# A change to a kernel

A Trainium2 kernel in Tile for eight cores. Each change is traced through the code before it is run; then its result is given, and at the end why.

## The inputs

From the reference program:

~~~python
kernel_name = 'mk_xattn_ffn_d1_seqx_r2_817f7c'
~~~

The reference program's inputs, by name, type and shape, before any split over the cores:

~~~text
x: bfloat16 [4, 1024, 512]
ctx_1024: bfloat16 [4, 1024, 512]
L0_ffn_W_r: bfloat16 [512, 512]
L0_ffn_W_k: bfloat16 [512, 512]
L0_ffn_W_v: bfloat16 [512, 512]
L0_ffn_mu_r: bfloat16 [512]
L0_ffn_mu_k: bfloat16 [512]
~~~

## The kernel

This version passes the check below.

~~~python
import numpy as np
import ml_dtypes
from contextlib import ExitStack
import concourse.bass as bass
from concourse import mybir
from concourse.libnrt import PhysicalAddress, get_dma_mask_from_physical, logical_to_physical_core_id
F32 = mybir.dt.float32
BF = mybir.dt.bfloat16
I32 = mybir.dt.int32
A = mybir.AluOpType
AF = mybir.ActivationFunctionType
BIG = 1.0e30
LANES, W, LAG = 32, 32, 2
S = (1024 + LAG * (LANES - 1)) // 2
CH = 32
NCH = (S + CH - 1) // CH
PADR = 64
RT = 5
SL = (PADR + RT * 128) * W
EPS = 1e-5
NT = NCH * CH + 1
GR = 16
TLAG = 36
NE = 644
NC = 69
def input_shard_spec():
    return {
        "x": (("core_a", "core_b"), None, None),
        "ctx_1024": (("core_a", "core_b"), None, None),
    }
def dap(t, off, dims):
    a = t[:].flatten() if len(t.shape) > 1 else t[:]
    return bass.AP(a.tensor, a.offset + off, [list(q) for q in dims])
def start_table():
    tab = np.zeros((2, NC), np.int32)
    for e in range(NC):
        if e < 32:
            f, b = (0, e), (0, 0, 31 - e)
        elif e < 64:
            f, b = (0, e - 32), (0, 0, max(30 - (e - 32), 0))
        else:
            di, db = [(1, 0), (0, 1), (2, 0), (1, 1), (0, 2)][e - 64]
            f, b = (di, 31), (1, db, 31)
        tab[0, e] = (S - 1 - f[0]) * 1024 + f[1]
        loc = 31 - b[0]
        tab[1, e] = (S - 1 - b[1] - LAG * loc) * 1024 + b[2] + W * loc
    return tab
def kernel(tc, ins, outs):
    nc = tc.nc
    x, ctx = ins["x"], ins["ctx_1024"]
    wr, wk, wv = ins["L0_ffn_W_r"], ins["L0_ffn_W_k"], ins["L0_ffn_W_v"]
    mur, muk = ins["L0_ffn_mu_r"], ins["L0_ffn_mu_k"]
    out = outs[0]
    DVE = nc.vector
    eye = np.eye(128, dtype=np.float32)
    tab_perm = nc.inline_tensor(np.stack([eye, eye[:, ::-1]]).astype(ml_dtypes.bfloat16), name="tab_perm")
    tab_jf = nc.inline_tensor(np.ascontiguousarray(eye[:, ::-1]), name="tab_jf")
    tab_dir = nc.inline_tensor(np.stack([np.zeros((128, 1)), np.ones((128, 1))]).astype(np.float32), name="tab_dir")
    tab_col = nc.inline_tensor(np.broadcast_to(np.arange(513, dtype=np.float32), (128, 513)).copy(), name="tab_col")
    tab_row = nc.inline_tensor((639.0 - 2048.0 - np.arange(NE, dtype=np.float32)).reshape(1, NE), name="tab_row")
    tab_pos = nc.inline_tensor(np.broadcast_to(1.0 + 4.0 * np.arange(NT, dtype=np.float32), (LANES, NT)).copy(), name="tab_pos")
    tab_start = nc.inline_tensor(start_table(), name="tab_start")
    edge = np.zeros((LANES, 1), np.float32)
    edge[LANES - 1] = BIG
    tab_edge = nc.inline_tensor(edge, name="tab_edge")
    pid = nc.partition_id()
    d = pid % 2
    with ExitStack() as st:
        cp = st.enter_context(tc.sbuf_pool(name="const", bufs=1))
        dp = st.enter_context(tc.tile_pool(name="dram", bufs=1, space=bass.MemoryType.DRAM))
        ps = st.enter_context(tc.psum_pool(name="ps", bufs=2))
        pst = st.enter_context(tc.psum_pool(name="pst", bufs=2))
        wp = st.enter_context(tc.sbuf_pool(name="work", bufs=2))
        dst = ExitStack()
        dpp = dst.enter_context(tc.sbuf_pool(name="dpp", bufs=1))
        epst = cp.tile([128, 1], F32, name="epst")
        nc.vector.memset(epst[:], EPS)
        perm = cp.tile([128, 128], BF, name="perm")
        dirv = cp.tile([128, 1], F32, name="dirv")
        nc.gpsimd.dma_start(out=perm[:], in_=tab_perm[bass.ds(d, 1), :, :].rearrange("o p f -> (o p) f"))
        Dd = dp.tile([LANES, SL], F32, name="Dd")
        pads = dpp.tile([LANES, GR, W], F32, name="pads", tag="E21")
        nc.vector.memset(pads[:], BIG)
        for q in range(PADR * W // 512):
            nc.gpsimd.dma_start(out=dap(Dd, q * 512, [[SL, LANES], [1, 512]]), in_=pads[:].rearrange("p a b -> p (a b)"))
        xTh = dpp.tile([128, 4, 1024], BF, name="xTh")
        xTl = dpp.tile([128, 4, 1024], BF, name="xTl")
        cT = dpp.tile([128, 4, RT * 128], BF, name="cT")
        augx = dpp.tile([6, 1024], BF, name="augx")
        augc = dpp.tile([6, RT * 128], BF, name="augc")
        pos = dpp.tile([LANES, NT], F32, name="pos")
        nc.gpsimd.dma_start(out=pos[:], in_=tab_pos[:, :])
        def split3(src, cols, c0):
            h = wp.tile([128, 1], F32, name="sp_h")
            nc.gpsimd.tensor_copy(cols[:, c0:c0 + 1], src)
            nc.gpsimd.tensor_tensor(out=h[:], in0=src, in1=cols[:, c0:c0 + 1], op=A.subtract)
            nc.gpsimd.tensor_copy(cols[:, c0 + 1:c0 + 2], h[:])
            nc.gpsimd.tensor_tensor(out=cols[:, c0 + 2:c0 + 3], in0=h[:], in1=cols[:, c0 + 1:c0 + 2], op=A.subtract)
        def trans(dst_, src, pm):
            p = pst.tile([128, 512], BF, name="tp")
            for k in range(4):
                nc.tensor.transpose(p[:, k * 128:(k + 1) * 128], src[:, k * 128:(k + 1) * 128], pm[:])
            nc.scalar.copy(dst_, p[:].rearrange("p (k f) -> p k f", k=4))
        def tr_aug(dst_, cols, pm):
            p = pst.tile([128, 512], BF, name="tpa")
            nc.tensor.transpose(p[0:6, 0:128], cols[:, 0:6], pm[:])
            nc.scalar.copy(dst_, p[0:6, 0:128])
        def halfneg(src):
            hv = wp.tile([128, 1], F32, name="hv")
            nc.gpsimd.tensor_scalar(out=hv[:], in0=src, scalar1=-0.5, scalar2=None, op0=A.mult)
            return hv
        def ctile(t, q=None):
            ct = wp.tile([128, 512], BF, name="ct")
            off = t * 128 + d * (896 - 256 * t)
            (q or nc.sync).dma_start(out=ct[:], in_=ctx[0, bass.ds(off, 128), :])
            sq = wp.tile([128, 512], BF, name="junk")
            aa = wp.tile([128, 1], F32, name="caa")
            nc.scalar.activation(sq[:], ct[:], AF.Square, accum_out=aa[:])
            ha = halfneg(aa[:])
            cols = wp.tile([128, 6], BF, name="ccols")
            nc.gpsimd.memset(cols[:], 1.0)
            split3(ha[:], cols, 3)
            trans(cT[:, :, t * 128:(t + 1) * 128], ct, perm)
            tr_aug(augc[:, t * 128:(t + 1) * 128], cols, perm)
        def ln_stats(src, sfx, np_=128):
            bs = wp.tile([128, 6], F32, name="bs" + sfx)
            nc.vector.bn_stats(bs[0:np_, :], src)
            mv = wp.tile([128, 2], F32, name="mv" + sfx)
            nc.vector.bn_aggr(mv[0:np_, :], bs[0:np_, :])
            rs = wp.tile([128, 1], F32, name="rs" + sfx)
            nc.scalar.activation(rs[0:np_, :], mv[0:np_, 1:2], AF.Sqrt, bias=epst[0:np_, :])
            nc.vector.reciprocal(rs[0:np_, :], rs[0:np_, :])
            return mv, rs
        xin = [dpp.tile([128, 4, 512], BF, name=f"xin{i}", tag=f"wn{i}") for i in range(2)]
        xcols = dpp.tile([128, 8, 6], BF, name="xcols")
        nc.gpsimd.memset(xcols[:], 1.0)
        xmv = dpp.tile([128, 8, 2], F32, name="xmv")
        xrs = dpp.tile([128, 8], F32, name="xrs")
        keepx = {}
        def xload(t, q):
            off = t * 128 + d * (896 - 256 * t)
            q.dma_start(out=xin[t // 4][:, t % 4, :], in_=x[0, bass.ds(off, 128), :])
        sp = dpp.tile([128, 9, 3], BF, name="sp")
        caa = dpp.tile([128, 1], F32, name="caa0")
        def xA(t):
            bs = wp.tile([128, 6], F32, name="bsx")
            nc.vector.bn_stats(bs[:], xin[t // 4][:, t % 4, :])
            nc.vector.bn_aggr(xmv[:, t, :], bs[:])
        def xR(b):
            nc.scalar.activation(xrs[:, b:b + 4], xmv[:, b:b + 4, 1], AF.Sqrt, bias=epst[:])
            nc.vector.reciprocal(xrs[:, b:b + 4], xrs[:, b:b + 4])
        scr = dpp.tile([128, NT * 33], F32, name="scr", tag="Tb")
        def xB(t):
            xn = scr[:, t * 512:(t + 1) * 512]
            nc.vector.tensor_scalar(out=xn, in0=xin[t // 4][:, t % 4, :], scalar1=xmv[:, t, 0:1], scalar2=xrs[:, t:t + 1], op0=A.subtract, op1=A.mult)
            xh = wp.tile([128, 512], BF, name="xh")
            nc.scalar.copy(xh[:], xn)
            xl = wp.tile([128, 512], BF, name="xl")
            nc.gpsimd.tensor_tensor(out=xl[:], in0=xn, in1=xh[:], op=A.subtract)
            keepx[t] = (xh, xl)
        def xH(t):
            trans(xTh[:, :, t * 128:(t + 1) * 128], keepx[t][0], perm)
        def xL(t):
            p = pst.tile([128, 512], BF, name="tp")
            for k in range(4):
                nc.tensor.transpose(p[:, k * 128:(k + 1) * 128], keepx[t][1][:, k * 128:(k + 1) * 128], perm[:])
            o = xTl[:, :, t * 128:(t + 1) * 128]
            i = p[:].rearrange("p (k f) -> p k f", k=4)
            if t < 4:
                nc.vector.tensor_copy(o, i)
            else:
                nc.scalar.copy(o, i)
        def xsplit(b, eng, withc):
            n = 5 if withc else 4
            hb = dpp.tile([128, 5], F32, name=f"hb{b}")
            h1 = dpp.tile([128, 5], F32, name=f"hc{b}")
            if withc:
                eng.tensor_scalar(out=hb[:, 4:5], in0=caa[:], scalar1=-0.5, scalar2=None, op0=A.mult)
            eng.tensor_tensor(out=hb[:, 0:4], in0=xmv[:, b:b + 4, 1], in1=xrs[:, b:b + 4], op=A.mult)
            yield
            eng.tensor_tensor(out=hb[:, 0:4], in0=hb[:, 0:4], in1=xrs[:, b:b + 4], op=A.mult)
            yield
            eng.tensor_scalar(out=hb[:, 0:4], in0=hb[:, 0:4], scalar1=-256.0, scalar2=None, op0=A.mult)
            yield
            v = sp[:, b:b + n, :] if b == 0 else sp[:, 5:9, :]
            eng.tensor_copy(v[:, :, 0], hb[:, 0:n])
            yield
            eng.tensor_tensor(out=h1[:, 0:n], in0=hb[:, 0:n], in1=v[:, :, 0], op=A.subtract)
            yield
            eng.tensor_copy(v[:, :, 1], h1[:, 0:n])
            yield
            eng.tensor_tensor(out=v[:, :, 2], in0=h1[:, 0:n], in1=v[:, :, 1], op=A.subtract)
            yield
            eng.tensor_copy(xcols[:, b:b + 4, 0:3], v[:, 0:4, :])
            if withc:
                eng.tensor_copy(ccol[:, 3:6], sp[:, 4, :])
            p = pst.tile([128, 512], BF, name="tpa")
            for q in range(4):
                nc.tensor.transpose(p[0:6, q * 128:(q + 1) * 128], xcols[:, b + q, :], perm[:])
            nc.scalar.copy(augx[:, b * 128:(b + 4) * 128], p[0:6, :])
            if withc:
                tr_aug(augc[:, 0:128], ccol, perm)
        ccol = dpp.tile([128, 6], BF, name="ccol")
        nc.gpsimd.memset(ccol[:], 1.0)
        def ctile0():
            ct = wp.tile([128, 512], BF, name="ct")
            off = d * 896
            nc.scalar.dma_start(out=ct[:], in_=ctx[0, bass.ds(off, 128), :])
            return ct
        def ctile0b(ct):
            sq = wp.tile([128, 512], BF, name="junk")
            nc.scalar.activation(sq[:], ct[:], AF.Square, accum_out=caa[:])
            trans(cT[:, :, 0:128], ct, perm)
        def dtile(r, c0, ncol):
            p = ps.tile([128, 512], F32, name="pd")
            rr = slice(r * 128, (r + 1) * 128)
            cc = slice(c0, c0 + ncol)
            for k in range(4):
                nc.tensor.matmul(p[:, 0:ncol], cT[:, k, rr], xTh[:, k, cc], start=(k == 0), stop=False)
                nc.tensor.matmul(p[:, 0:ncol], cT[:, k, rr], xTl[:, k, cc], start=False, stop=False)
            nc.tensor.matmul(p[:, 0:ncol], augc[:, rr], augx[:, cc], start=False, stop=True)
            d2 = wp.tile([128, 512], F32, name="d2")
            nc.scalar.activation(d2[:, 0:ncol], p[:, 0:ncol], AF.Relu, scale=-2.0)
            nc.scalar.activation(d2[:, 0:ncol], d2[:, 0:ncol], AF.Sqrt)
            nc.sync.dma_start(
                out=dap(Dd, (c0 // W) * SL + (PADR + r * 128) * W, [[W, 128], [SL, ncol // W], [1, W]]),
                in_=d2[:, 0:ncol].rearrange("p (l c) -> p l c", c=W))
        P33 = 33
        Dt = [dpp.tile([LANES, CH, P33], F32, name=f"Dt{i}") for i in range(2)]
        for t_ in Dt:
            nc.gpsimd.memset(t_[:, :, 0:1], 0.0)
            nc.gpsimd.memset(t_[0:1, :, 0:1], BIG)
        Rt = [dpp.tile([LANES, CH, P33], F32, name=f"Rt{i}") for i in range(2)]
        Mt = [dpp.tile([LANES, CH, P33], F32, name=f"Mt{i}") for i in range(2)]
        nc.gpsimd.memset(Mt[0][:, 0:2, 0:1], BIG)
        Rm = dpp.tile([LANES, P33], F32, name="Rm")
        nc.gpsimd.memset(Rm[:], BIG)
        nc.gpsimd.memset(Rm[0:1, 0:1], 0.0)
        E1 = [dpp.tile([LANES, GR, W], F32, name=f"E1{i}") for i in range(2)]
        E2 = [dpp.tile([LANES, GR, W], F32, name=f"E2{i}") for i in range(2)]
        Bt = [dpp.tile([LANES, GR, W], F32, name=f"Bt{i}") for i in range(3)]
        tiny = cp.tile([LANES, 1], F32, name="tiny")
        nc.gpsimd.memset(tiny[:], 1.0e-35)
        ka1 = cp.tile([LANES, 1], F32, name="ka1")
        nc.gpsimd.memset(ka1[:], -2047.5)
        khf = cp.tile([LANES, 1], F32, name="khf")
        nc.gpsimd.memset(khf[:], 0.5)
        def loadD(k, s0=0, n=CH):
            nc.sync.dma_start(
                out=Dt[k % 2][:, s0:s0 + n, 1:33],
                in_=dap(Dd, (k * CH + s0 + PADR) * W, [[SL - LAG * W, LANES], [W, n], [1, W]]))
        def Rrow(t, a, b):
            if t < 0:
                return Rm[:, a:b]
            return Rt[(t // CH) % 2][:, t % CH, a:b]
        def Mrow(t, a, b):
            return Mt[(t // CH) % 2][:, t % CH, a:b]
        def xD(q):
            dtile(0, q * 128, 128)
            loadD(0, q * 8, 8)
        mask = [31] + list(range(31))
        where = {}
        bend = []
        nt = [0]
        groups = [(q, GR) for q in range(0, 512, GR)] + [(q, 8) for q in range(512, 528, 8)]
        ng = [0]
        def bulk(t0, n):
            g = ng[0]
            ng[0] += 1
            if t0 >= 496 and not bend:
                bend.append(dpp.tile([LANES, 64, W], F32, name="bend", tag="xTh"))
            b = bend[0][:, t0 - 496:t0 - 496 + n, :] if t0 >= 496 else Bt[g % 3][:, 0:n, :]
            for q in range(n):
                where[t0 + q] = b[:, q, :]
            k, o = t0 // CH, t0 % CH
            e1, e2 = E1[g % 2], E2[g % 2]
            R, M = Rt[k % 2], Mt[k % 2]
            a = 0
            if o == 0:
                nc.gpsimd.tensor_tensor(out=e1[:, 0, :], in0=Rrow(t0 - 1, 1, 33), in1=Rrow(t0 - 1, 0, 32), op=A.subtract)
                a = 1
            nc.gpsimd.tensor_tensor(out=e1[:, a:n, :], in0=R[:, o - 1 + a:o - 1 + n, 1:33], in1=R[:, o - 1 + a:o - 1 + n, 0:32], op=A.subtract)
            nc.gpsimd.tensor_tensor(out=e2[:, 0:n, :], in0=R[:, o:o + n, 0:32], in1=M[:, o:o + n, 1:33], op=A.subtract)
            nc.scalar.activation(e1[:, 0:n, :], e1[:, 0:n, :], AF.Sign, bias=tiny[:])
            nc.scalar.activation(e1[:, 0:n, :], e1[:, 0:n, :], AF.Identity, scale=-2048.5, bias=ka1[:])
            nc.scalar.activation(e2[:, 0:n, :], e2[:, 0:n, :], AF.Sign, bias=tiny[:])
            nc.scalar.activation(e2[:, 0:n, :], e2[:, 0:n, :], AF.Identity, scale=0.5, bias=khf[:])
            nc.gpsimd.tensor_tensor(out=e2[:, 0:n, :], in0=e2[:, 0:n, :], in1=e1[:, 0:n, :], op=A.mult)
            pa = pos[:, t0 + 1:t0 + 1 + n]
            pb = bass.AP(pa.tensor, pa.offset, [list(q) for q in pa.ap] + [[0, W]])
            nc.gpsimd.tensor_tensor(out=b, in0=e2[:, 0:n, :], in1=pb, op=A.add)
        def bulk_dve(t0, n, et, h):
            k, o = t0 // CH, t0 % CH
            e1, e2 = et[:, h:h + 8, :], et[:, h + 32:h + 40, :]
            R, M = Rt[k % 2], Mt[k % 2]
            b = bend[0][:, t0 - 496:t0 - 496 + n, :]
            for q in range(n):
                where[t0 + q] = b[:, q, :]
            V = nc.vector
            V.tensor_tensor(out=e1[:, 0:n, :], in0=R[:, o - 1:o - 1 + n, 0:32], in1=R[:, o - 1:o - 1 + n, 1:33], op=A.is_le)
            yield
            V.tensor_tensor(out=e2[:, 0:n, :], in0=M[:, o:o + n, 1:33], in1=R[:, o:o + n, 0:32], op=A.is_le)
            yield
            V.tensor_scalar(out=e1[:, 0:n, :], in0=e1[:, 0:n, :], scalar1=-4097.0, scalar2=1.0, op0=A.mult, op1=A.add)
            yield
            V.tensor_tensor(out=e2[:, 0:n, :], in0=e2[:, 0:n, :], in1=e1[:, 0:n, :], op=A.mult)
            yield
            pa = pos[:, t0 + 1:t0 + 1 + n]
            pb = bass.AP(pa.tensor, pa.offset, [list(q) for q in pa.ap] + [[0, W]])
            V.tensor_tensor(out=b, in0=e2[:, 0:n, :], in1=pb, op=A.add)
            yield
        def tmax(t):
            nc.vector.tensor_tensor(out=Tb[:, t + 1, 1:33], in0=Tb[:, t, 0:32], in1=where[t], op=A.max)
        wt, mix = {}, {}
        def wprep(nm, w_, m_):
            wn = dpp.tile([128, 4, 512], BF, name="wn", tag="wn1" if nm == "r" else "wn0")
            nc.sync.dma_start(out=wn[:], in_=w_[:, :].rearrange("(n p) c -> p n c", p=128))
            w1 = cp.tile([128, 4, 512], BF, name="w1" + nm)
            if m_ is not None:
                mb_ = cp.tile([128, 4], BF, name="mub" + nm)
                nc.sync.dma_start(out=mb_[:], in_=m_[:].rearrange("(k p) -> p k", p=128))
                mf = cp.tile([128, 4], F32, name="muf" + nm)
                nc.gpsimd.tensor_copy(mf[:], mb_[:])
                mn = cp.tile([128, 4], F32, name="mun" + nm)
                nc.gpsimd.tensor_scalar(out=mn[:], in0=mf[:], scalar1=-1.0, scalar2=1.0, op0=A.mult, op1=A.add)
                mix[nm] = (mf, mn)
            if nm == "k":
                wt["ka"] = wa = cp.tile([128, 4, 512], BF, name="wka")
                wt["kb"] = wb = cp.tile([128, 4, 512], BF, name="wkb")
            for k in range(4):
                p = pst.tile([128, 512], BF, name="tp")
                for n in range(4):
                    nc.tensor.transpose(p[:, n * 128:(n + 1) * 128], wn[:, n, k * 128:(k + 1) * 128], ident[:])
                nc.scalar.copy(w1[:, k, :], p[:])
                if nm == "k":
                    nc.scalar.activation(wa[:, k, :], p[:], AF.Identity, scale=mf[:, k:k + 1])
                    nc.scalar.activation(wb[:, k, :], p[:], AF.Identity, scale=mn[:, k:k + 1])
            wt[nm] = w1
        with tc.manual_schedule(engines={e_.engine for e_ in (nc.vector, nc.sync, nc.scalar, nc.gpsimd, nc.tensor)}):
            dum = cp.tile([128, 1], F32, name="dum")
            nc.scalar.activation(dum[:], epst[:], AF.Sqrt)
            ct0 = ctile0()
            for q in range(8):
                xload(q, nc.sync)
            for q in range(4):
                xA(q)
            ctile0b(ct0)
            xR(0)
            g = xsplit(0, nc.vector, True)
            next(g)
            xB(0)
            next(g)
            next(g)
            next(g)
            xB(1)
            next(g)
            next(g)
            next(g)
            xH(0)
            next(g, None)
            xB(2)
            xL(0)
            xH(1)
            dtile(0, 0, 128)
            xB(3)
            xL(1)
            xH(2)
            dtile(0, 128, 128)
            loadD(0, 0, 8)
            xA(4)
            xL(2)
            xH(3)
            dtile(0, 256, 128)
            loadD(0, 8, 8)
            xA(5)
            xL(3)
            xA(6)
            xA(7)
            dtile(0, 384, 128)
            loadD(0, 16, 8)
            xR(4)
            loadD(0, 24, 8)
            g = xsplit(4, nc.vector, False)
            for t in range(4, 8):
                next(g)
                if t > 5:
                    xH(t - 2)
                    xL(t - 2)
                xB(t)
                if t > 5:
                    next(g)
            next(g)
            next(g, None)
            for t in range(4, 8):
                if t > 5:
                    xH(t)
                    xL(t)
                dtile(0, t * 128, 128)
                if t > 4:
                    loadD(1, (t - 5) * 8, 8)
            loadD(1, 24, 8)
            Tb = dpp.tile([LANES, NT, P33], I32, name="Tb", tag="Tb")
            nc.gpsimd.tensor_scalar(out=Tb[:, :, 0], in0=pos[:], scalar1=-1.0, scalar2=None, op0=A.add)
            nc.gpsimd.memset(Tb[:, 0, 1:33], 0)
            ev = cp.tile([1, NE], I32, name="ev")
            nc.gpsimd.memset(ev[:], 0)
            tot = cp.tile([LANES, NC], F32, name="tot")
            nc.gpsimd.memset(tot[:], -3.0e38)
            mx = cp.tile([LANES, 32], F32, name="mx")
            nc.gpsimd.memset(mx[:], 0.0)
            me = cp.tile([LANES, 32], F32, name="me")
            nc.gpsimd.memset(me[:], 0.0)
        with tc.manual_schedule(engines={nc.vector.engine, nc.sync.engine}):
            for t in range(S):
                k = t // CH
                if t % CH == 4 and k >= 1 and k + 1 < NCH:
                    loadD(k + 1)
                    if k % 4 == 1 and k // 4 + 1 < RT:
                        r = k // 4 + 1
                        ctile(r)
                        dtile(r, 0, 512)
                        if r < 4:
                            dtile(r, 512, 512)
                if t == 64:
                    ident = cp.tile([128, 128], BF, name="ident")
                    nc.sync.dma_start(out=ident[:], in_=tab_perm[0, :, :])
                    jf = cp.tile([128, 128], F32, name="jf")
                    nc.sync.dma_start(out=jf[:], in_=tab_jf[:, :])
                    nc.sync.dma_start(out=dirv[:], in_=tab_dir[bass.ds(d, 1), :, :].rearrange("o p f -> (o p) f"))
                    edg = cp.tile([LANES, 1], F32, name="edg")
                    nc.sync.dma_start(out=edg[:], in_=tab_edge[:, :])
                    stt = cp.tile([1, NC], I32, name="stt")
                    nc.sync.dma_start(out=stt[:], in_=tab_start[bass.ds(d, 1), :])
                    rowc = cp.tile([1, NE], F32, name="rowc")
                    nc.sync.dma_start(out=rowc[:], in_=tab_row[:, :])
                    col = cp.tile([128, 513], F32, name="col")
                    nc.sync.dma_start(out=col[:], in_=tab_col[:, :])
                if t == 160:
                    wprep("k", wk, muk)
                if t == 224:
                    wprep("r", wr, mur)
                if t == 288:
                    wprep("v", wv, None)
                if t == 352:
                    cN = cp.tile([128, 8, 512], BF, name="cN")
                    nc.sync.dma_start(out=cN[:], in_=ctx[0, :, :].rearrange("(n p) c -> p n c", p=128))
                    xm = cp.tile([128, 4, 512], BF, name="xm")
                    nc.sync.dma_start(out=xm[:], in_=x[0, bass.ds(d * 512, 512), :].rearrange("(n p) c -> p n c", p=128))
                    xhalo = cp.tile([1, 512], BF, name="xhalo")
                    nc.sync.dma_start(out=xhalo[:], in_=x[0, bass.ds(d * 511, 1), :])
                nc.vector.tensor_tensor(out=Mrow(t, 1, 33), in0=Rrow(t - 1, 0, 32), in1=Rrow(t - 1, 1, 33), op=A.min)
                if t >= 1 and t + 1 < S:
                    nc.vector.stream_shuffle(Mrow(t + 1, 0, 1), Rrow(t - 1, 32, 33), mask)
                if t >= S - 20 and nt[0] < t - 17:
                    tmax(nt[0])
                    nt[0] += 1
                nc.vector.tensor_tensor_scan(Rrow(t, 0, 33), Mrow(t, 0, 33), Dt[k % 2][:, t % CH, :], BIG, A.min, A.add)
                if nt[0] <= t - (TLAG if t < S - 20 else 16):
                    tmax(nt[0])
                    nt[0] += 1
                for g0, gn in groups:
                    if g0 + gn - 1 == t:
                        bulk(g0, gn)
            pay = cp.tile([LANES, 34], F32, name="pay")
            nc.vector.tensor_copy(pay[:, 33:34], Rrow(S - 3, 32, 33))
            nc.vector.tensor_copy(pay[:, 32:33], Rrow(S - 2, 32, 33))
            nc.vector.tensor_copy(pay[:, 0:32], Rrow(S - 1, 1, 33))
            pe = cp.tile([LANES, 8, 34], F32, name="pe")
            with tc.collective(replica_groups=[list(range(8))], shared_outs=[pe[:]], sems=1) as cc:
                (rs_,) = cc.sems
                cc.remote_dma_broadcast_einops(pe[:], pay[:], remote_sem=rs_, repeat="R p f -> S p R f")
                cc.wait_inc(rs_, 16, acquire=[pe[:]])
            vp = (nc.vector.partition_id() // 2) * 2
            et = dpp.tile([LANES, 64, W], F32, name="et", tag="xTl")
            pr0 = cp.tile([LANES, 2, 34], F32, name="pr0")
            xr_ = cp.tile([LANES, 34], F32, name="xr_")
            yr_ = cp.tile([LANES, 3], F32, name="yr_")
            mi = cp.tile([LANES, 8], mybir.dt.uint32, name="mi")
            met = cp.tile([LANES, 32], F32, name="met")
            mxt = cp.tile([LANES, 32], F32, name="mxt")
            mx2 = cp.tile([1, 8], F32, name="mx2")
            mi2 = cp.tile([1, 8], mybir.dt.uint32, name="mi2")
            mie = cp.tile([1, 32], I32, name="mie")
            mil = cp.tile([1, 1], I32, name="mil")
            def rev(ap, n):
                return bass.AP(ap.tensor, ap.offset + n - 1, [list(ap.ap[0]), [-1, n]])
            def meet():
                f = pr0[:, 0, :]
                def neg(o, a_, b_):
                    nc.vector.scalar_tensor_tensor(out=o, in0=a_, scalar=-1.0, in1=b_, op0=A.mult, op1=A.subtract)
                yield nc.vector.tensor_copy(pr0[:], pe[:, bass.ds(vp, 2), :])
                yield nc.vector.stream_shuffle(xr_[:], pr0[:, 1, :], [31 - q for q in range(32)])
                nc.vector.stream_shuffle(yr_[:], pr0[:, 1, 31:34], [max(30 - q, 0) for q in range(32)])
                yield neg(tot[:, 0:32], f[:, 0:32], rev(xr_[:, 0:32], 32))
                nc.vector.tensor_scalar(out=yr_[:], in0=yr_[:], scalar1=edg[:], scalar2=None, op0=A.add)
                yield neg(tot[:, 32:63], f[:, 0:31], rev(xr_[:, 0:31], 31))
                neg(tot[:, 64:65], f[:, 32:33], yr_[:, 0:1])
                yield neg(tot[:, 65:66], f[:, 31:32], yr_[:, 1:2])
                neg(tot[:, 66:67], f[:, 33:34], yr_[:, 0:1])
                yield neg(tot[:, 67:68], f[:, 32:33], yr_[:, 1:2])
                yield neg(tot[:, 68:69], f[:, 31:32], yr_[:, 2:3])
                yield nc.vector.max(mx[:, 0:8], tot[:])
                yield nc.vector.max_index(mi[:], mx[:, 0:8], tot[:])
                nc.vector.transpose(mxt[:], mx[:])
                yield nc.vector.tensor_copy(me[:, 0:1], mi[:, 0:1])
                yield nc.vector.max(mx2[:], mxt[0:1, :])
                yield nc.vector.transpose(met[:], me[:])
                yield nc.vector.max_index(mi2[:], mx2[:], mxt[0:1, :])
                yield nc.vector.tensor_copy(mie[:], met[0:1, :])
                yield nc.vector.tensor_copy(mil[:], mi2[:, 0:1])
            def rows_to(n, last):
                for _ in range(n):
                    if nt[0] < last:
                        tmax(nt[0])
                        nt[0] += 1
            ba, bb, mt = bulk_dve(528, 8, et, 0), bulk_dve(536, S - 536, et, 8), meet()
            for g_ in (ba, ba, bb, ba, bb, ba, bb):
                next(g_)
            rows_to(1, 528)
            next(ba)
            rows_to(1, 528)
            for _ in bb:
                rows_to(2, 536)
            rows_to(2, 536)
            while nt[0] < S:
                rows_to(1, S)
                next(mt, None)
            for _ in mt:
                pass
        eng = nc.sync
        sg1 = 1 - (eng.partition_id() % 2) * 2
        WHY = "the backtrack only visits cells of the table and stops when the row turns negative"
        with tc.tile_critical(name="walk"):
            ri, rj, rv, rt, rx, rs0 = [eng.alloc_register(n) for n in ("wi", "wj", "wv", "wt", "wx", "ws")]
            def alu(o, x_, y_, op):
                eng.reg_alu(o, x_, y_, op)
            def idx(rg, lo, hi):
                return nc.s_assert_within(eng.snap(rg, donate=True), lo, hi, skip_runtime_bounds_check_because=WHY)
            l0 = eng.value_load(mil[0:1, 0:1], min_val=0, max_val=LANES - 1)
            e0 = eng.value_load(mie[0:1, bass.ds(l0, 1)], min_val=0, max_val=NC - 1)
            eng.reg_load(rv, stt[0:1, bass.ds(e0, 1)])
            alu(ri, rv, 10, A.logical_shift_right)
            alu(rt, ri, 1024, A.mult)
            alu(rj, rv, rt, A.subtract)
            eng.reg_mov(rv, sg1 * l0)
            alu(rt, rv, LAG, A.mult)
            alu(ri, ri, rt, A.subtract)
            alu(rt, rv, W, A.mult)
            alu(rj, rj, rt, A.add)
            alu(rt, rj, ri, A.subtract)
            alu(rt, rt, 2048, A.add)
            alu(rt, rt, 2, A.mult)
            eng.reg_mov(rs0, 639)
            alu(rs0, rs0, ri, A.subtract)
            eng.store(ev[0:1, bass.ds(idx(rs0, 0, NE - 1), 1)], rt)
            def hop(lane, ra, rb):
                alu(ra, ri, 33, A.mult)
                alu(ra, ra, rj, A.add)
                alu(ra, ra, (LAG * lane + 1) * 33 + 1 - W * lane, A.add)
                eng.reg_load(rv, Tb[:].rearrange("p a b -> p (a b)")[lane:lane + 1, bass.ds(idx(ra, 0, NT * 33 - 1), 1)])
                alu(rx, rv, 2, A.logical_shift_right)
                alu(rt, rx, LAG * lane + 1, A.subtract)
                alu(rj, rj, ri, A.subtract)
                alu(rj, rj, rt, A.add)
                alu(rx, rx, 4, A.mult)
                alu(rx, rv, rx, A.subtract)
                alu(rv, rx, 1, A.logical_shift_right)
                alu(ri, rt, rv, A.subtract)
                alu(rt, rv, 2, A.mult)
                alu(rx, rx, rt, A.subtract)
                alu(rj, rj, rx, A.subtract)
                alu(rt, rj, ri, A.subtract)
                alu(rt, rt, 2048, A.add)
                alu(rt, rt, 2, A.mult)
                alu(rt, rt, rv, A.add)
                alu(rb, rx, ri, A.subtract)
                alu(rb, rb, 639, A.add)
                eng.store(ev[0:1, bass.ds(idx(rb, 0, NE - 1), 1)], rt)
            def rjge(v):
                return eng.snap(rj, donate=True) >= v
            for grp in range(LANES // 8 - 1, -1, -1):
                with eng.If_cmp(rj, grp * 8 * W, "IS_GE"):
                    for lane in range(grp * 8 + 7, grp * 8 - 1, -1):
                        regs = [eng.alloc_register(f"w{c}{lane}") for c in "abcd"]
                        with eng.If_cmp(rj, lane * W, "IS_GE"):
                            hop(lane, *regs[0:2])
                            with eng.While(lambda: rjge(lane * W)):
                                hop(lane, *regs[2:4])
                        for r_ in regs:
                            eng.free_register(r_)
        dst.close()
        lp = st.enter_context(tc.sbuf_pool(name="late", bufs=1))
        late = tc.manual_schedule(engines={e_.engine for e_ in (nc.vector, nc.scalar, nc.gpsimd, nc.tensor)})
        late.__enter__()
        evu = lp.tile([1, NE], I32, name="evu")
        nc.vector.tensor_scalar(out=evu[:], in0=ev[:], scalar1=1, scalar2=None, op0=A.bitwise_and)
        evk = lp.tile([1, NE], I32, name="evk")
        nc.vector.tensor_scalar(out=evk[:], in0=ev[:], scalar1=1, scalar2=None, op0=A.logical_shift_right)
        U = lp.tile([1, NE], F32, name="Uf")
        nc.gpsimd.tensor_copy(U[:], evu[:])
        Kf = lp.tile([1, NE], F32, name="Kf")
        nc.vector.tensor_copy(Kf[:], evk[:])
        keep = lp.tile([1, NE], F32, name="keep")
        nc.vector.tensor_scalar(out=keep[:], in0=Kf[:], scalar1=0.0, scalar2=None, op0=A.is_equal)
        fill = lp.tile([1, NE], F32, name="fill")
        nc.vector.tensor_tensor_scan(fill[:], keep[:], Kf[:], 0.0, A.mult, A.add)
        unc = lp.tile([1, NE], F32, name="unc")
        nc.vector.tensor_scalar(out=unc[:], in0=fill[:], scalar1=0.0, scalar2=4097.0, op0=A.is_equal, op1=A.mult)
        ES = lp.tile([1, 2, NE], F32, name="ES")
        nc.vector.tensor_tensor(out=ES[:, 0, :], in0=fill[:], in1=rowc[:], op=A.add)
        nc.vector.scalar_tensor_tensor(out=ES[:, 1, 0:640], in0=ES[:, 0, 1:641], scalar=1.0, in1=U[:, 1:641], op0=A.add, op1=A.subtract)
        nc.vector.tensor_tensor(out=ES[:, 1, 0:640], in0=ES[:, 1, 0:640], in1=unc[:, 0:640], op=A.add)
        one = lp.tile([1, 1], F32, name="one")
        nc.gpsimd.memset(one[:], 1.0)
        pm = ps.tile([128, 512], F32, name="pm", tag="pd")
        for a in range(2):
            for n in range(5):
                nc.tensor.matmul(pm[:, a * 5 + n:a * 5 + n + 1], ES[0:1, a, n * 128:(n + 1) * 128], one[:], start=True, stop=True)
        warm = pst.tile([128, 512], F32, name="warm", tag="tpa")
        def keep_clock(n):
            for q in range(n):
                nc.tensor.matmul(warm[:], ident[:], cN[:, q, :], start=True, stop=True)
        keep_clock(7)
        mine = lp.tile([128, 10], F32, name="mine")
        nc.vector.tensor_copy(mine[:], pm[:, 0:10])
        every = lp.tile([128, 8, 10], F32, name="every")
        with tc.collective(replica_groups=[list(range(8))], shared_outs=[every[:]], sems=1) as cc:
            (rs2,) = cc.sems
            cc.remote_dma_broadcast_einops(every[:], mine[:], remote_sem=rs2, repeat="R p f -> S p R f")
            cc.wait_inc(rs2, 16, acquire=[every[:]])
        pr = lp.tile([128, 2, 10], F32, name="pr")
        pb = (nc.vector.partition_id() // 2) * 2
        nc.vector.tensor_copy(pr[:], every[:, bass.ds(pb, 2), :])
        jp = pst.tile([128, 512], F32, name="jp", tag="tp")
        nc.tensor.matmul(jp[:, 0:10], jf[:], pr[:, 0, :], start=True, stop=True)
        keep_clock(2)
        L0 = lp.tile([128, 2, 8], F32, name="L0")
        L1 = lp.tile([128, 2, 8], F32, name="L1")
        nc.vector.memset(L0[:, 0, 5:8], 9000.0)
        nc.vector.memset(L0[:, 1, 5:8], -9000.0)
        nc.vector.memset(L1[:, 0, 0:3], 9000.0)
        nc.vector.memset(L1[:, 1, 0:3], -9000.0)
        nc.vector.tensor_scalar(out=L1[:, :, 3:8], in0=pr[:, 1, :].rearrange("p (a n) -> p a n", a=2), scalar1=-1.0, scalar2=1023.0, op0=A.mult, op1=A.add)
        nc.vector.tensor_copy(L0[:, 0, 0:5], rev(jp[:, 5:10], 5))
        nc.vector.tensor_copy(L0[:, 1, 0:5], rev(jp[:, 0:5], 5))
        LH = lp.tile([128, 2, 8], F32, name="LH")
        nc.vector.tensor_tensor(out=LH[:, 0, :], in0=L0[:, 0, :], in1=L1[:, 0, :], op=A.min)
        nc.vector.tensor_tensor(out=LH[:, 1, :], in0=L0[:, 1, :], in1=L1[:, 1, :], op=A.max)
        shv = lp.tile([128, 1], F32, name="shv")
        nc.vector.tensor_scalar(out=shv[:], in0=dirv[:], scalar1=512.0, scalar2=-1.0, op0=A.mult, op1=A.add)
        LHc = lp.tile([128, 2, 8], F32, name="LHc")
        nc.vector.tensor_scalar(out=LHc[:], in0=LH[:], scalar1=shv[:], scalar2=None, op0=A.subtract)
        half = lp.tile([128, 8], F32, name="half")
        nc.vector.tensor_tensor(out=half[:], in0=LH[:, 1, :], in1=LH[:, 0, :], op=A.subtract)
        nc.vector.tensor_scalar(out=half[:], in0=half[:], scalar1=0.5, scalar2=None, op0=A.mult)
        nmid = lp.tile([128, 8], F32, name="nmid")
        nc.vector.tensor_tensor(out=nmid[:], in0=LH[:, 1, :], in1=LH[:, 0, :], op=A.add)
        nc.vector.tensor_scalar(out=nmid[:], in0=nmid[:], scalar1=-0.5, scalar2=shv[:], op0=A.mult, op1=A.add)
        Sel = lp.tile([128, 8, 513], BF, name="Sel")
        x1 = lp.tile([128, 4, 512], F32, name="x1")
        hT = lp.tile([128, 4, 513], BF, name="hT")
        kaT = lp.tile([128, 4, 512], BF, name="kaT")
        oo = lp.tile([128, 4, 512], BF, name="oo")
        eo = [lp.tile([128, 8, 512], BF, name=f"eo{m}") for m in range(4)]
        ap_ = {m: ps.tile([128, 512], F32, name="at", tag="pd" if m % 2 == 0 else "pd2") for m in (1, 2, 3, 0)}
        gp = lp.tile([128, 513], F32, name="selg7")
        nc.gpsimd.tensor_scalar(out=gp[:], in0=col[:], scalar1=LHc[:, 0, 7:8], scalar2=LHc[:, 1, 7:8], op0=A.max, op1=A.min)
        g0 = lp.tile([128, 513], F32, name="selg0")
        nc.vector.tensor_scalar(out=g0[:], in0=col[:], scalar1=LHc[:, 0, 0:1], scalar2=LHc[:, 1, 0:1], op0=A.max, op1=A.min)
        nc.vector.tensor_tensor(out=Sel[:, 0, :], in0=g0[:], in1=col[:], op=A.is_equal)
        def att_x(m):
            nc.tensor.matmul(ap_[m][:], ident[:], xm[:, m, :], start=True, stop=False)
        def att_n(m, n):
            nc.tensor.matmul(ap_[m][:], Sel[:, n, 1 + m * 128:1 + (m + 1) * 128], cN[:, n, :], start=False, stop=(n == 7))
        for m in (1, 2, 3, 0):
            att_x(m)
        for n in range(8):
            if n == 7:
                nc.vector.tensor_tensor(out=Sel[:, n, :], in0=gp[:], in1=col[:], op=A.is_equal)
            elif n > 0:
                g = lp.tile([128, 513], F32, name=f"selg{1 + n % 3}", tag=f"selg{1 + n % 3}")
                nc.scalar.activation(g[:], col[:], AF.Abs, bias=nmid[:, n:n + 1])
                nc.vector.tensor_scalar(out=Sel[:, n, :], in0=g[:], scalar1=half[:, n:n + 1], scalar2=None, op0=A.is_le)
            att_n(1, n)
            att_n(2, n)
        for n in range(8):
            att_n(3, n)
        bsl = {m: lp.tile([128, 6], F32, name=f"bsl{m}") for m in range(4)}
        mvl = {m: lp.tile([128, 2], F32, name=f"mvl{m}") for m in range(4)}
        rsl = {m: lp.tile([128, 1], F32, name=f"rsl{m}") for m in range(4)}
        nml = {m: lp.tile([128, 1], F32, name=f"nml{m}") for m in range(4)}
        hhl = {}
        def bn(m):
            nc.vector.bn_stats(bsl[m][:], ap_[m][:])
            nc.vector.bn_aggr(mvl[m][:], bsl[m][:])
            nc.scalar.activation(rsl[m][:], mvl[m][:, 1:2], AF.Sqrt, bias=epst[:])
        def rc(m):
            rc_v(m)
            rc_a(m)
        def rc_v(m):
            nc.vector.reciprocal(rsl[m][:], rsl[m][:])
            nc.vector.scalar_tensor_tensor(out=nml[m][:], in0=mvl[m][:, 0:1], scalar=-1.0, in1=rsl[m][:], op0=A.mult, op1=A.mult)
        def rc_a(m):
            hhl[m] = lp.tile([128, 512], BF, name=f"hhl{m}")
            nc.scalar.activation(hhl[m][:], ap_[m][:], AF.Identity, bias=nml[m][:], scale=rsl[m][:])
        def tp(m):
            q = pst.tile([128, 512], BF, name="tp")
            for k in range(4):
                nc.tensor.transpose(q[:, k * 128:(k + 1) * 128], hhl[m][:, k * 128:(k + 1) * 128], ident[:])
            nc.vector.tensor_copy(hT[:, :, 1 + m * 128:1 + (m + 1) * 128], q[:].rearrange("p (k f) -> p k f", k=4))
        def xc(m):
            nc.scalar.copy(x1[:, m, :], ap_[m][:])
        hal = lp.tile([128, 4], BF, name="hal")
        hev = lp.tile([128, 8, 4], BF, name="hev")
        def halo_send():
            nc.vector.tensor_copy(hal[:], hT[:, :, 512])
            with tc.collective(replica_groups=[list(range(8))], shared_outs=[hev[:]], sems=1) as cc:
                cc.remote_dma_broadcast_einops(hev[:], hal[:], remote_sem=cc.sems[0], repeat="R p f -> S p R f")
                cc.wait_inc(cc.sems[0], 16, acquire=[hev[:]])
        def halo_use():
            nc.vector.tensor_scalar(out=hT[:, :, 0], in0=hev[:, bass.ds(pb, 1), :].rearrange("p a f -> p (a f)"),
                                    scalar1=dirv[:], scalar2=None, op0=A.mult)
        rx = lp.tile([128, 4, 512], BF, name="rx")
        kx = lp.tile([128, 4, 256], BF, name="kx")
        tms = {}
        def mix_a(key, nm, t0, ks=range(4)):
            for k in ks:
                tms[key, k] = lp.tile([128, 256], F32, name=f"tm{key}{k}")
                if k < 2:
                    nc.scalar.activation(tms[key, k][:], hT[:, k, 1 + t0:257 + t0], AF.Identity, scale=mix[nm][0][:, k:k + 1])
                else:
                    nc.gpsimd.tensor_scalar(out=tms[key, k][:], in0=hT[:, k, 1 + t0:257 + t0], scalar1=mix[nm][0][:, k:k + 1], scalar2=None, op0=A.mult)
        def mix_b(key, nm, t0, dst_, ks=range(4)):
            for k in ks:
                nc.vector.scalar_tensor_tensor(out=dst_[:, k, :], in0=hT[:, k, t0:256 + t0], scalar=mix[nm][1][:, k:k + 1], in1=tms[key, k][:], op0=A.mult, op1=A.add)
        def ffn_k(hv, dd):
            t0 = hv * 256
            p = (pst.tile([128, 512], F32, name="pk", tag="tpa") if dd % 2 else ps.tile([128, 512], F32, name="pd")) if hv else ps.tile([128, 512], F32, name="pd")
            ds_ = slice(dd * 128, (dd + 1) * 128)
            for k in range(4):
                if hv == 1:
                    nc.tensor.matmul(p[:, 0:256], wt["ka"][:, k, ds_], hT[:, k, 1 + t0:257 + t0], start=(k == 0), stop=False)
                    nc.tensor.matmul(p[:, 0:256], wt["kb"][:, k, ds_], hT[:, k, t0:256 + t0], start=False, stop=(k == 3))
                else:
                    nc.tensor.matmul(p[:, 0:256], wt["k"][:, k, ds_], kx[:, k, :], start=(k == 0), stop=(k == 3))
            rl = wp.tile([128, 512], F32, name="rl", tag="d2")
            nc.scalar.activation(rl[:, 0:256], p[:, 0:256], AF.Relu)
            nc.vector.tensor_tensor(out=kaT[:, dd, t0:t0 + 256], in0=rl[:, 0:256], in1=rl[:, 0:256], op=A.mult)
        def ffn_r(m):
            p = pst.tile([128, 512], F32, name="pd3", tag="tpa")
            for k in range(4):
                nc.tensor.matmul(p[:], rx[:, k, m * 128:128 + m * 128], wt["r"][:, k, :], start=(k == 0), stop=(k == 3))
            sg = wp.tile([128, 512], F32, name="sg", tag="xn")
            nc.scalar.activation(sg[:], p[:], AF.Sigmoid)
            return sg
        def ffn_v(m, sg, cuts, eng3=None):
            p2 = ps.tile([128, 512], F32, name="pd2")
            for c0, c1 in cuts:
                for k in range(4):
                    nc.tensor.matmul(p2[:, c0:c1], kaT[:, k, m * 128:(m + 1) * 128], wt["v"][:, k, c0:c1], start=(k == 0), stop=(k == 3))
                nc.vector.tensor_tensor(out=sg[:, c0:c1], in0=sg[:, c0:c1], in1=p2[:, c0:c1], op=A.mult)
                (eng3 or nc.vector).tensor_tensor(out=oo[:, m, c0:c1], in0=sg[:, c0:c1], in1=x1[:, m, c0:c1], op=A.add)
        sgd = lp.tile([128, 1], F32, name="sgd")
        bn(1)
        bn(2)
        rc(1)
        bn(3)
        rc(2)
        rc(3)
        for n in range(4):
            att_n(0, n)
        tp(1)
        for n in range(4, 7):
            att_n(0, n)
        tp(2)
        att_n(0, 7)
        xc(1)
        xc(2)
        tp(3)
        mix_a("r1", "r", 256, (2, 3))
        halo_send()
        bn(0)
        ffn_k(1, 0)
        nc.scalar.activation(sgd[:], epst[:], AF.Sigmoid)
        rc_v(0)
        ffn_k(1, 1)
        mix_b("r1", "r", 256, rx[:, :, 256:512], (2, 3))
        rc_a(0)
        ffn_k(1, 2)
        mix_a("r1", "r", 256, (0, 1))
        mix_b("r1", "r", 256, rx[:, :, 256:512], (0, 1))
        ffn_k(1, 3)
        tp(0)
        mix_a("k0", "k", 0)
        mix_a("r0", "r", 0)
        halo_use()
        mix_b("k0", "k", 0, kx)
        sg2 = ffn_r(2)
        xc(3)
        ffn_v(2, sg2, [(0, 512)])
        mix_b("r0", "r", 0, rx[:, :, 0:256])
        sg3 = ffn_r(3)
        xc(0)
        ffn_v(3, sg3, [(0, 512)])
        for dd in range(4):
            ffn_k(0, dd)
        sg0 = ffn_r(0)
        ffn_v(0, sg0, [(0, 512)])
        sg1_ = ffn_r(1)
        ffn_v(1, sg1_, [(0, 256), (256, 512)])
        late.__exit__(None, None, None)
        PIECES = [(2, 0, 512), (3, 0, 512), (0, 0, 512), (1, 0, 256), (1, 256, 512)]
        outv = out[:, :, :].rearrange("b t c -> (b t) c").rearrange("(r m p) c -> m p r c", r=8, p=128)
        with tc.collective(replica_groups=[list(range(8))], shared_outs=[e[:] for e in eo], sems=5) as cc:
            for arm in tc.SwitchCoreId([mybir.EngineType.Pool, mybir.EngineType.SP]):
                me = arm.logical % 8
                src = logical_to_physical_core_id(arm.logical, arm.node_id_4)
                if me != 0:
                    dst = logical_to_physical_core_id(arm.logical - me, arm.node_id_4)
                    peer = PhysicalAddress.from_phys(dst, node_id=arm.node_id_4)
                    mask = get_dma_mask_from_physical(src, dst)
                    for q, (m, c0, c1) in enumerate(PIECES):
                        cc.remote_dma(eo[m][:, me, c0:c1], oo[:, m, c0:c1], remote_sem=cc.sems[q], pid=peer.pnc,
                                      routing_id=peer.rid, dma_engine_mask=mask)
                else:
                    cc.wait_entry_barrier(synchronizes=[e[:] for e in eo])
                    for q, (m, c0, c1) in enumerate(PIECES):
                        nc.sync.dma_start(out=outv[m][:, 0, c0:c1], in_=oo[:, m, c0:c1])
                        n = 0
                        for r in range(1, 8):
                            other = logical_to_physical_core_id(arm.logical + r, arm.node_id_4)
                            n += bin(get_dma_mask_from_physical(other, src)).count("1")
                        cc.wait_inc(cc.sems[q], n, acquire=[eo[m][:, 1:8, c0:c1]])
                        nc.sync.dma_start(out=outv[m][:, 1:8, c0:c1], in_=eo[m][:, 1:8, c0:c1])
~~~

## The check

Each version is built for the chip and then run in the instruction-level simulator with its race detector on. The run must end, and the outputs must be finite and agree with the reference within bounds. A version can fail by a data race, a semaphore race, a deadlock, NaN or inf, wrong values, a read of memory that it has not written, or a refusal by the build. The simulator fills memory that was never written with NaN and refuses most reads of bytes that still belong to an earlier tile. Tile gives a tile its slot at its first write; tiles of one tag take their slots in the order in which the code first writes them, while other ready work may be reordered; a deadlock over slots is found when the kernel is built.

## Change 1, to the kernel above

~~~diff
--- before.py
+++ after.py
@@ -58,7 +58,7 @@
     tab_dir = nc.inline_tensor(np.stack([np.zeros((128, 1)), np.ones((128, 1))]).astype(np.float32), name="tab_dir")
     tab_col = nc.inline_tensor(np.broadcast_to(np.arange(513, dtype=np.float32), (128, 513)).copy(), name="tab_col")
     tab_row = nc.inline_tensor((639.0 - 2048.0 - np.arange(NE, dtype=np.float32)).reshape(1, NE), name="tab_row")
-    tab_pos = nc.inline_tensor(np.broadcast_to(1.0 + 4.0 * np.arange(NT, dtype=np.float32), (LANES, NT)).copy(), name="tab_pos")
+    tab_pos = nc.inline_tensor(4.0 * (np.arange(NT, dtype=np.float32)[None, :] - LAG * np.arange(LANES, dtype=np.float32)[:, None] + 63.0), name="tab_pos")
     tab_start = nc.inline_tensor(start_table(), name="tab_start")
     edge = np.zeros((LANES, 1), np.float32)
     edge[LANES - 1] = BIG
@@ -242,7 +242,7 @@
         tiny = cp.tile([LANES, 1], F32, name="tiny")
         nc.gpsimd.memset(tiny[:], 1.0e-35)
         ka1 = cp.tile([LANES, 1], F32, name="ka1")
-        nc.gpsimd.memset(ka1[:], -2047.5)
+        nc.gpsimd.memset(ka1[:], -2047.0)
         khf = cp.tile([LANES, 1], F32, name="khf")
         nc.gpsimd.memset(khf[:], 0.5)
         def loadD(k, s0=0, n=CH):
@@ -282,7 +282,7 @@
             nc.gpsimd.tensor_tensor(out=e1[:, a:n, :], in0=R[:, o - 1 + a:o - 1 + n, 1:33], in1=R[:, o - 1 + a:o - 1 + n, 0:32], op=A.subtract)
             nc.gpsimd.tensor_tensor(out=e2[:, 0:n, :], in0=R[:, o:o + n, 0:32], in1=M[:, o:o + n, 1:33], op=A.subtract)
             nc.scalar.activation(e1[:, 0:n, :], e1[:, 0:n, :], AF.Sign, bias=tiny[:])
-            nc.scalar.activation(e1[:, 0:n, :], e1[:, 0:n, :], AF.Identity, scale=-2048.5, bias=ka1[:])
+            nc.scalar.activation(e1[:, 0:n, :], e1[:, 0:n, :], AF.Identity, scale=-2049.0, bias=ka1[:])
             nc.scalar.activation(e2[:, 0:n, :], e2[:, 0:n, :], AF.Sign, bias=tiny[:])
             nc.scalar.activation(e2[:, 0:n, :], e2[:, 0:n, :], AF.Identity, scale=0.5, bias=khf[:])
             nc.gpsimd.tensor_tensor(out=e2[:, 0:n, :], in0=e2[:, 0:n, :], in1=e1[:, 0:n, :], op=A.mult)
@@ -301,7 +301,7 @@
             yield
             V.tensor_tensor(out=e2[:, 0:n, :], in0=M[:, o:o + n, 1:33], in1=R[:, o:o + n, 0:32], op=A.is_le)
             yield
-            V.tensor_scalar(out=e1[:, 0:n, :], in0=e1[:, 0:n, :], scalar1=-4097.0, scalar2=1.0, op0=A.mult, op1=A.add)
+            V.tensor_scalar(out=e1[:, 0:n, :], in0=e1[:, 0:n, :], scalar1=-4098.0, scalar2=2.0, op0=A.mult, op1=A.add)
             yield
             V.tensor_tensor(out=e2[:, 0:n, :], in0=e2[:, 0:n, :], in1=e1[:, 0:n, :], op=A.mult)
             yield
@@ -400,7 +400,7 @@
                     loadD(1, (t - 5) * 8, 8)
             loadD(1, 24, 8)
             Tb = dpp.tile([LANES, NT, P33], I32, name="Tb", tag="Tb")
-            nc.gpsimd.tensor_scalar(out=Tb[:, :, 0], in0=pos[:], scalar1=-1.0, scalar2=None, op0=A.add)
+            nc.gpsimd.tensor_scalar(out=Tb[:, :, 0], in0=pos[:], scalar1=1.0, scalar2=None, op0=A.add)
             nc.gpsimd.memset(Tb[:, 0, 1:33], 0)
             ev = cp.tile([1, NE], I32, name="ev")
             nc.gpsimd.memset(ev[:], 0)
@@ -531,7 +531,7 @@
         sg1 = 1 - (eng.partition_id() % 2) * 2
         WHY = "the backtrack only visits cells of the table and stops when the row turns negative"
         with tc.tile_critical(name="walk"):
-            ri, rj, rv, rt, rx, rs0 = [eng.alloc_register(n) for n in ("wi", "wj", "wv", "wt", "wx", "ws")]
+            ri, rj, rv, rt, rx, rs0, rd, rk = [eng.alloc_register(n) for n in ("wi", "wj", "wv", "wt", "wx", "ws", "wd", "wk")]
             def alu(o, x_, y_, op):
                 eng.reg_alu(o, x_, y_, op)
             def idx(rg, lo, hi):
@@ -547,44 +547,40 @@
             alu(ri, ri, rt, A.subtract)
             alu(rt, rv, W, A.mult)
             alu(rj, rj, rt, A.add)
-            alu(rt, rj, ri, A.subtract)
-            alu(rt, rt, 2048, A.add)
-            alu(rt, rt, 2, A.mult)
+            alu(rd, rj, ri, A.subtract)
+            alu(rd, rd, 2048, A.add)
+            alu(rt, rd, 2, A.mult)
             eng.reg_mov(rs0, 639)
             alu(rs0, rs0, ri, A.subtract)
             eng.store(ev[0:1, bass.ds(idx(rs0, 0, NE - 1), 1)], rt)
+            eng.reg_mov(rk, 704)
+            alu(ri, ri, 64, A.add)
+            alu(rj, rj, 2112, A.add)
             def hop(lane, ra, rb):
                 alu(ra, ri, 33, A.mult)
                 alu(ra, ra, rj, A.add)
-                alu(ra, ra, (LAG * lane + 1) * 33 + 1 - W * lane, A.add)
+                alu(ra, ra, (LAG * lane + 1) * 33 + 1 - W * lane - 33 * 64 - 2112, A.add)
                 eng.reg_load(rv, Tb[:].rearrange("p a b -> p (a b)")[lane:lane + 1, bass.ds(idx(ra, 0, NT * 33 - 1), 1)])
-                alu(rx, rv, 2, A.logical_shift_right)
-                alu(rt, rx, LAG * lane + 1, A.subtract)
-                alu(rj, rj, ri, A.subtract)
-                alu(rj, rj, rt, A.add)
-                alu(rx, rx, 4, A.mult)
-                alu(rx, rv, rx, A.subtract)
-                alu(rv, rx, 1, A.logical_shift_right)
-                alu(ri, rt, rv, A.subtract)
-                alu(rt, rv, 2, A.mult)
-                alu(rx, rx, rt, A.subtract)
-                alu(rj, rj, rx, A.subtract)
-                alu(rt, rj, ri, A.subtract)
-                alu(rt, rt, 2048, A.add)
-                alu(rt, rt, 2, A.mult)
-                alu(rt, rt, rv, A.add)
-                alu(rb, rx, ri, A.subtract)
-                alu(rb, rb, 639, A.add)
+                alu(rx, rv, 3, A.bitwise_and)
+                alu(rt, rv, 2, A.logical_shift_right)
+                alu(rb, rk, rt, A.subtract)
+                alu(rd, rd, rx, A.add)
+                alu(rd, rd, 1, A.subtract)
+                alu(rx, rx, 1, A.logical_shift_right)
+                alu(ri, rt, rx, A.subtract)
+                alu(rj, rd, ri, A.add)
+                alu(rt, rd, 2, A.mult)
+                alu(rt, rt, rx, A.add)
                 eng.store(ev[0:1, bass.ds(idx(rb, 0, NE - 1), 1)], rt)
             def rjge(v):
                 return eng.snap(rj, donate=True) >= v
             for grp in range(LANES // 8 - 1, -1, -1):
-                with eng.If_cmp(rj, grp * 8 * W, "IS_GE"):
+                with eng.If_cmp(rj, grp * 8 * W + 2112, "IS_GE"):
                     for lane in range(grp * 8 + 7, grp * 8 - 1, -1):
                         regs = [eng.alloc_register(f"w{c}{lane}") for c in "abcd"]
-                        with eng.If_cmp(rj, lane * W, "IS_GE"):
+                        with eng.If_cmp(rj, lane * W + 2112, "IS_GE"):
                             hop(lane, *regs[0:2])
-                            with eng.While(lambda: rjge(lane * W)):
+                            with eng.While(lambda: rjge(lane * W + 2112)):
                                 hop(lane, *regs[2:4])
                         for r_ in regs:
                             eng.free_register(r_)
~~~

### Trace

1. The hunks in order.
 - `tab_pos` becomes 4·(n − 2·lane + 63), a [32, 545] table that is now per lane.
 - `ka1` becomes −2047, and the ScalarE scale becomes −2049.
 - `bulk_dve` uses −4098 and 2.
 - `Tb[:, :, 0]` becomes pos+1.
 - The walk gains registers `rd` and `rk`, biases `ri` by 64 and `rj` by 2112, and has a new `hop` decode and biased thresholds.
 - No pool tag, PSUM bank, semaphore, tile shape or DMA changes.

2. Table and shape. S = (1024+62)//2 = 543, NCH = 17, NT = 545. The two broadcast float32 arrays give (32, 545), matching `pos`. Python scalars leave the dtype float32. The smallest entry is 4·(0−62+63) = 4 and the largest is 4·(544+63) = 2428, all exact. `pos` is loaded by the same DMA and is read only by `bulk`, `bulk_dve` and the `Tb` column fill, and all three are adapted below.

3. Encoding in `bulk`. Sign +1 (diagonal cheaper or equal) gives −2049−2047 = −4096; sign −1 gives 2049−2047 = 2. `e2` is 1 when M is no larger than the left neighbour, else 0. With P = n − 2·lane + 63 the cell holds 4P (left), 4P+2 (up) or 4P−4096 (diagonal). Old codes were 1, 2 and −4095 above 4n. In `bulk_dve`, `is_le` gives 1 → −4098+2 = −4096 and 0 → 2. Both producers agree for t = 528..542.

4. Does max still choose the latest event? `Tb[t+1,c] = max(Tb[t,c-1], b)`. Inherited values are at most 4(P−1)+2 = 4P−2, below 4P, so left and up win. A diagonal value is at most 2428−4096 = −1668, below the nonnegative inherited value, so inheritance wins. The edge column holds 4P+1, and row t+1 inherits it from n = t. Ordering holds.

5. Event rows. Lane l handles row i at t = i+2l, so n = t+1 gives P = i+64. The edge inherited by a diagonal at row i comes from n = t, so P = (i−1)+64, the row of the destination cell. Codes 0, 1, 2 thus mean left, edge and up.

6. Start of the walk. `rd` = j−i+2048; the first `ev` word is 2·rd at 639−i, computed before `alu(ri, ri, 64, A.add)`, as formerly. Then ri = i+64 and rj = j+2112. The `Tb` address is 33(i+64)+j+2112+(2l+1)·33+1−32l−2112−2112. As 33·64 = 2112, this is 33i + j + (2l+1)·33 + 1 − 32l, the old address. The immediate is now negative, −4190 for lane 0 and −3136 for lane 31. The old code kept −1 in `ri` and multiplied `l0` by `sg1` = −1, so signed register arithmetic is already relied on; the printed lines do not settle how the builder encodes a negative immediate.

7. Decode of one hop, code by code, with d = j−i.
 - Left at row e: rx=0, rt=e+64, rd→d−1, ri=e+64, rj=rd+ri=(new j)+2112, word 2·rd.
 - Up: rx=2, rd→d+1, rx→1, ri=e+63, word 2·rd+1.
 - Edge: rx=1, rd unchanged, rx→0, ri=P.
 All three give the old new-cell and the old word. `rx` is shifted only after `rd` used it, and `rt` is overwritten only after `ri` and `rb` used it.

8. The store slot. `alu(rb, rk, rt, A.subtract)` gives 704−P. For left and up this is 640−e; the old `rx - ri + 639` gave 1−e+639 and 0−(e−1)+639, equal. For an edge with destination row i', the new slot is 640−i' and the old was 639−i'. This differs by one. Does it lose information?

9. Slot s belongs to row 639−s, so the edge word now sits on row i'−1 with the unchanged diagonal and U = 0. Row i' itself: if row i'+1 had lefts, the last one wrote slot 639−i' with this d; otherwise `fill` carries d from an earlier slot. Row i'−1: if row i' next has a left or an up, that event writes 640−i' and overwrites the edge word; if the next move is diagonal, d is right there. No earlier event can already own slot 640−i', since the walk only now arrives at row i'. No up flag lies at 639−i', since an edge leaves row i'+1 by a diagonal, and `fill` plus U read the same. The suspicion closes.

10. Last hop. At (0,0) M comes from `Rm[0:1, 0:1]` = 0, diagonal, so the edge value is 4·63+1 = 253: ri = 63, rj = 2048+63 = 2111, the loop test against 2112 ends, slot 704−63 = 641 < 644. Formerly slot 640 was written. Is slot 640, read by `ES[:, 0, 1:641]`, now short of a value? Lefts in row 0 write 640 with the final d; otherwise `fill` carries d = 0+2048 into it. U there is 0. Slot 641 is past every later read that reaches `pm`.

11. `nc.gpsimd.memset(Tb[:, 0, 1:33], 0)` now decodes as "left" with P = 0. Can a hop reach it or a cell of a negative row? At i = 0 every cell but (0,0) has M near BIG and a finite left neighbour, column 0 being the previous lane's last cell by the lag-2 shuffle; it therefore stores 4·64. Diagonals stop there, and lane 0's (0,0) takes the edge word. Not reached.

12. A middle trip: lane 5, i = 200, j = 170, up at row 195. P = 259, word 4·259+2 = 1038; rx=2, rt=259, rb=445 = 640−195, rd=2018+1, ri=258 (row 194), rj=2277 → j=165. The old column for the up at row 195 is 195−30 = 165. Agrees.

13. Ordering and resources. All walk operations stay on one engine inside the critical block, with the same load and store per hop. Two registers are added and no SBUF. Thresholds such as 24·32+2112 = 2880 match the bias. The register limit is not printed.

14. Weighing. Every encoding and decoding pair agrees; the riskiest new access is the `ev` store at 704−P for an edge, closed by `fill` together with the later overwrite of the same slot. A small doubt stays with the negative immediate and two registers at build time. The forecast is a pass.

Verdict before the run: it passes the check (chance of passing: 88 in 100).

### Result

The version failed with a data race.

~~~text
concourse.bass_interp.WorkerRaceCondition: Worker process crashed during simulation: 1 (exit code 1)
Worker 1 raised bass_rust.RaceCondition: Single-core race (core 0)
WRITE(ev_521) without proper synchronization with prior op WRITE(ev_521) which a TENSOR_STORE or WRITE instruction posted: outstanding until its engine's next drain or next then_inc for which sequencer_sends_update holds (the TENSOR_STORE's own or a nop(nofuse=True)'s; not a datapath instruction's, an activation table load's or an INC_SWDGE_SEM's); this WRITE is ordered after neither.
Prior Instruction I-4593 :  SP TensorSave out=[dt.int32@ev_521_set:R[SP_tmp_18437][[644, 1], [1, 1]], dt.int32@ev_521_set:R[SP_tpb_base_hi][[644, 1], [1, 1]]] in=[R[SP_wt]]  layer=timed_kernel
Current Instruction I-4631 :  SP TensorSave out=[dt.int32@ev_521_set:R[SP_tmp_18455][[644, 1], [1, 1]], dt.int32@ev_521_set:R[SP_tpb_base_hi][[644, 1], [1, 1]]] in=[R[SP_wt]]  layer=timed_kernel
Prior Instruction Traceback:
File "kernel.py", line 582, in kernel
hop(lane, *regs[0:2])
File "kernel.py", line 574, in hop
eng.store(ev[0:1, bass.ds(idx(rb, 0, NE - 1), 1)], rt)
Current Instruction Traceback:
File "kernel.py", line 582, in kernel
hop(lane, *regs[0:2])
File "kernel.py", line 574, in hop
eng.store(ev[0:1, bass.ds(idx(rb, 0, NE - 1), 1)], rt)
~~~

## Trying a fix

The message reports two SP `TensorSave` writes to `ev`, both from `hop(lane, *regs[0:2])`, the later ordered after neither a drain nor a qualifying `then_inc`. `alu(rb, rk, rt, A.subtract)` gives 704−P. An edge entering row i' has P = i'+64 and stores at 640−i'. If the entry cell holds left or up, the next lane's first hop has the same P and stores there again, likely the reported pair. Step 9 counted on that overwrite for the value, but the first store may still be outstanding. The old code put the edge word at 639−i'. A repair can give edges that slot. Only code 1 is odd, so subtracting the cell's low bit moves edges alone; a drain per hop would keep the needless double store.

~~~diff
--- before.py
+++ after.py
@@ -565,4 +565,6 @@
                 alu(rt, rv, 2, A.logical_shift_right)
                 alu(rb, rk, rt, A.subtract)
+                alu(rv, rv, 1, A.bitwise_and)
+                alu(rb, rb, rv, A.subtract)
                 alu(rd, rd, rx, A.add)
                 alu(rd, rd, 1, A.subtract)
~~~

Left and up keep 640−e, an edge returns to 639−i', and the last hop stores at 640, so every slot and word equals those of the passing kernel. `rv` is free once `rx` and `rt` are taken, and no register is added. A left directly before an edge can still share a slot, but it could there too on the same inputs. What remains is a value fault that the race hid, such as in the biased address. Chance of passing: 93 in 100.

The patched version passed the check.

The run confirms that the edge's old slot clears the reported race on these inputs and that the outputs agree; the patched version was not run on a chip. It cures the fault with no added order, giving up only the shorter slot arithmetic by two register operations. Repeated lefts in one row and a left followed by an up in that row still share a slot, and so does a left before an edge whose destination is the row just above. The passing kernel uses the same slots, and nothing printed shows a drain between such stores; where the inputs bring such a pair without one, it would want a drain or distinct slots.

## Why change 1 failed

The rule comes from the message: a store that SP has posted stays outstanding until that engine's next drain or a qualifying `then_inc`, so a second write of the same bytes is unordered even on the same queue. Before the change the old `rx - ri + 639` kept this pair apart, with the edge one slot below the event that follows it, although no drain stood between them.

The trace in hindsight. Step 9 reached the exact overlap: "that event writes 640-i' and overwrites the edge word". It tested only whether the final word was right, assuming that the second store lands last, and closed there. Step 13 then closed ordering with "All walk operations stay on one engine", which is queue order and not completion order, and counted "the same load and store per hop" without comparing addresses. Step 14 repeated the closure, resting on "the later overwrite of the same slot".

The one-off difference found in step 8 was itself the loss of a separation. Whether the walk meets such a pair depends on the inputs, but the possibility was visible in the printed code. The slot arithmetic of step 8 and the decode of step 7 recount correctly; the patched version keeps the decode and the left and up slots, moves only the edge slot, and passed.

To carry over. When a change recomputes the address of a register-driven `eng.store`, check whether consecutive stores can now hit the same element. If they can, look for a drain or a qualifying `then_inc` between them; being on one engine does not order posted stores for the checker.
